# A change to a kernel

A Trainium2 kernel in Tile for eight cores. Each change is traced through the code before it is run; then its result is given, and at the end why.

## The inputs

From the reference program:

~~~python
kernel_name = 'mk_seq_postln_d1_jaxref_r8_bbdcb9'
~~~

The reference program's inputs, by name, type and shape, before any split over the cores:

~~~text
L0_attn_x: bfloat16 [1, 1024, 256]
L0_attn_wq: bfloat16 [2048, 256]
L0_attn_wk: bfloat16 [512, 256]
L0_attn_wv: bfloat16 [512, 256]
L0_attn_wo: bfloat16 [256, 2048]
L0_attn_q_gamma: bfloat16 [128]
L0_attn_k_gamma: bfloat16 [128]
L0_ffn_sw1: bfloat16 [2, 256, 176]
L0_ffn_sb1: bfloat16 [2, 176]
L0_ffn_sw2: bfloat16 [2, 176, 256]
L0_ffn_sb2: bfloat16 [2, 256]
L0_ffn_rw1: bfloat16 [32, 256, 176]
L0_ffn_rb1: bfloat16 [32, 176]
L0_ffn_rw2: bfloat16 [32, 176, 256]
L0_ffn_rb2: bfloat16 [32, 256]
L0_ffn_router_w: bfloat16 [256, 32]
L0_ffn_router_b: bfloat16 [32]
~~~

## The kernel

This version passes the check below.

~~~python
from contextlib import ExitStack
import concourse.bass as bass
import concourse.tile as tile
from concourse import mybir
BF = mybir.dt.bfloat16
F16 = mybir.dt.float16
F32 = mybir.dt.float32
ACT = mybir.ActivationFunctionType
ALU = mybir.AluOpType
AX = mybir.AxisListType
ENG = mybir.EngineType
T = 1024
D = 256
HD = 128
NB = 8
NE = 32
HID = 176
RT = 44
NT = 47
CAP = 50.0
EPS_QK = 1e-6
EPS_LN = 1e-5
GROUPS = [list(range(8))]
ORDER = [3, 7, 6, 5, 4, 2, 1, 0]
def input_shard_spec():
    r = ("core_a", "core_b", "hbm")
    kv = ("core_a", "core_b")
    return {
        "L0_attn_wq": (r, None),
        "L0_attn_wk": (kv, None),
        "L0_attn_wv": (kv, None),
        "L0_attn_wo": (None, r),
    }
def kernel(tc, ins, outs):
    nc = tc.nc
    x = ins["L0_attn_x"][0]
    wq, wk, wv, wo = (ins["L0_attn_" + n] for n in ("wq", "wk", "wv", "wo"))
    qg, kg = ins["L0_attn_q_gamma"], ins["L0_attn_k_gamma"]
    sw1, sb1, sw2, sb2 = (ins["L0_ffn_" + n] for n in ("sw1", "sb1", "sw2", "sb2"))
    rw1, rb1, rw2, rb2 = (ins["L0_ffn_" + n] for n in ("rw1", "rb1", "rw2", "rb2"))
    rtw, rtb = ins["L0_ffn_router_w"], ins["L0_ffn_router_b"]
    out = outs[0][0]
    mm = nc.tensor.matmul
    act = nc.scalar.activation
    V = nc.vector
    G = nc.gpsimd
    S = nc.sync
    with ExitStack() as top:
        cp = top.enter_context(tc.sbuf_pool(name="const", bufs=1))
        wp = top.enter_context(tc.sbuf_pool(name="work", bufs=2))
        sp = top.enter_context(tc.sbuf_pool(name="small", bufs=4))
        x_sb = cp.tile([128, NB, D], BF, name="x_sb")
        wqk_sb = cp.tile([128, 4, D], BF, name="wqk_sb")
        wo_sb = cp.tile([128, 2, D], BF, name="wo_sb")
        gam = cp.tile([128, 2], BF, name="gam")
        x_own = cp.tile([128, D], BF, name="x_own")
        xr = x.rearrange("(b p) d -> p b d", p=128)
        S.dma_start(out=x_sb[:, 0:2, :], in_=xr[:, 0:2, :])
        nc.scalar.dma_start(out=wqk_sb[:, 2, :], in_=wk[:, :])
        S.dma_start(out=x_sb[:, 2:4, :], in_=xr[:, 2:4, :])
        nc.scalar.dma_start(out=wqk_sb[:, 0:2, :], in_=wq.rearrange("(h p) d -> p h d", p=128))
        S.dma_start(out=x_sb[:, 4:6, :], in_=xr[:, 4:6, :])
        nc.scalar.dma_start(out=wqk_sb[:, 3, :], in_=wv[:, :])
        S.dma_start(out=x_sb[:, 6:8, :], in_=xr[:, 6:8, :])
        S.dma_start(out=gam[:, 0:1], in_=qg.rearrange("(p o) -> p o", o=1))
        S.dma_start(out=gam[:, 1:2], in_=kg.rearrange("(p o) -> p o", o=1))
        S.dma_start(out=wo_sb[:], in_=wo.rearrange("(c p) h -> p c h", p=128))
        pid = S.partition_id()
        S.dma_start(out=x_own[:], in_=x.rearrange("(p s) d -> s p d", s=8)[bass.ds(pid, 1), :, :].rearrange("o p d -> (o p) d"))
        b1m = cp.tile([128, 3, 128], BF, name="b1m")
        G.memset(b1m[:], 0.0)
        rbt = rb1.rearrange("e h -> (e h)").rearrange("(t p) -> t p", p=128)
        for r in range(4):
            for v in range(3):
                t0 = 16 * v + 4 * r
                if t0 < RT:
                    S.dma_start(out=b1m[32 * r:32 * r + 4, v, :], in_=rbt[t0:t0 + 4, :])
        sbf = sb1.rearrange("e h -> (e h)")
        S.dma_start(out=b1m[96:98, 2, :], in_=sbf[0:256].rearrange("(t p) -> t p", p=128))
        S.dma_start(out=b1m[98:99, 2, 0:96], in_=sbf[256:352].rearrange("(o p) -> o p", o=1))
        b2r = cp.tile([32, D], BF, name="b2r")
        S.dma_start(out=b2r[:], in_=rb2[:, :])
        b2s = cp.tile([2, D], BF, name="b2s")
        S.dma_start(out=b2s[:], in_=sb2[:, :])
        rw_b = cp.tile([128, 2, NE], BF, name="rw_b")
        S.dma_start(out=rw_b[:], in_=rtw.rearrange("(k p) e -> p k e", p=128))
        rb_b = cp.tile([1, NE], BF, name="rb_b")
        S.dma_start(out=rb_b[:], in_=rtb.rearrange("(o e) -> o e", o=1))
        w1 = cp.tile([128, 2, NE * HID], BF, name="w1")
        w1s = cp.tile([128, 2, 2 * HID], BF, name="w1s")
        w2 = cp.tile([128, NT, D], BF, name="w2")
        w1v = w1.rearrange("p k (e h) -> p k e h", h=HID)
        r1v = rw1.rearrange("e (k p) h -> p k e h", p=128)
        for k in range(2):
            S.dma_start(out=w1s[:, k, :].rearrange("p (e h) -> p e h", h=HID),
                        in_=sw1.rearrange("e (k p) h -> p k e h", p=128)[:, k, :, :])
        for e0 in range(0, NE, 16):
            for k in range(2):
                S.dma_start(out=w1v[:, k, e0:e0 + 16, :], in_=r1v[:, k, e0:e0 + 16, :])
        s2v = sw2.rearrange("e r d -> (e r) d")
        S.dma_start(out=w2[:, 44:46, :], in_=s2v[0:256, :].rearrange("(t p) d -> p t d", p=128))
        S.dma_start(out=w2[0:96, 46, :], in_=s2v[256:352, :])
        r2v = rw2.rearrange("e r d -> (e r) d").rearrange("(t p) d -> p t d", p=128)
        for t0 in range(0, RT, 11):
            S.dma_start(out=w2[:, t0:t0 + 11, :], in_=r2v[:, t0:t0 + 11, :])
        id_b = cp.tile([128, 128], BF, name="id_b")
        id_h = cp.tile([128, 128], F16, name="id_h")
        id_f = cp.tile([128, 128], F32, name="id_f")
        maskl = cp.tile([128, 128], BF, name="maskl")
        maskp = cp.tile([128, 128], F16, name="maskp")
        ones_b = cp.tile([128, 128], BF, name="ones_b")
        ind = cp.tile([128, 4, 128], BF, name="ind")
        sel = cp.tile([128, 3, 4, 128], BF, name="sel")
        sel_f = sel.rearrange("p v c q -> p v (c q)")
        rw_f = cp.tile([128, 2, NE], F32, name="rw_f")
        rb_f = cp.tile([1, NE], F32, name="rb_f")
        gg = cp.tile([128, 1], F32, name="gg")
        epsq = cp.tile([128, 1], F32, name="epsq")
        epsk = cp.tile([128, 1], F32, name="epsk")
        epsl = cp.tile([128, 1], F32, name="epsl")
        half2 = cp.tile([2, 128], BF, name="half2")
        ones_f = cp.tile([1, 128], F32, name="ones_f")
        warm = cp.tile([128, 512], BF, name="warm")
        xT = cp.tile([128, 2, T], BF, name="xT")
        wT = cp.tile([128, 2, 4, 128], BF, name="wT")
        woT = cp.tile([128, 2, D], BF, name="woT")
        qT = cp.tile([128, 2, T], BF, name="qT")
        kT = cp.tile([128, T], BF, name="kT")
        v_sb = cp.tile([128, NB, 128], BF, name="v_sb")
        cq = cp.tile([128, 2, NB], F32, name="cq")
        recv = cp.tile([128, 8, D], BF, name="recv")
        def affine(o, pattern, cmp, fill, base, cm):
            G.affine_select(out=o, in_=o, pattern=pattern, compare_op=cmp, fill=fill, base=base, channel_multiplier=cm)
        def sel_pieces():
            for r in range(4):
                yield ind[32 * r:32 * r + 4], [[1, 4], [0, 128]], ALU.is_equal, 0.0, 0, -1
            for r in range(4):
                o = sel_f[32 * r:32 * r + 32]
                yield o, [[2048, 3], [1, 512]], ALU.is_ge, 0.0, 512 * r, -HID
                yield o, [[-2048, 3], [-1, 512]], ALU.is_ge, 0.0, HID - 1 - 512 * r, HID
        with tc.collective(replica_groups=GROUPS, shared_outs=[recv[:]], sems=1) as cc, \
                tc.manual_schedule(engines={ENG.PE, ENG.Activation, ENG.DVE, ENG.Pool}), ExitStack() as work:
            V.memset(warm[:], 0.0)
            V.memset(id_b[:], 1.0)
            V.memset(epsq[:], EPS_QK * HD * CAP * CAP)
            V.memset(epsk[:], EPS_QK)
            V.memset(epsl[:], EPS_LN)
            V.memset(maskl[:], 0.0)
            V.memset(maskp[:], 0.0)
            V.memset(ones_b[:], 1.0)
            V.memset(id_h[:], 1.0)
            V.memset(id_f[:], 1.0)
            V.memset(half2[:], 0.5)
            V.memset(ones_f[:], 1.0)
            affine(id_b[:], [[-1, 128]], ALU.is_equal, 0.0, 0, 1)
            affine(id_h[:], [[-1, 128]], ALU.is_equal, 0.0, 0, 1)
            affine(maskl[:], [[-1, 128]], ALU.is_ge, -1e30, 0, 1)
            affine(maskp[:], [[-1, 128]], ALU.is_ge, -1000.0, 0, 1)
            affine(id_f[:], [[-1, 128]], ALU.is_equal, 0.0, 0, 1)
            G.memset(ind[:], 1.0)
            G.memset(sel[:], 1.0)
            pieces = sel_pieces()
            def acopy(o, i):
                act(o, i, ACT.Copy)
            nc.scalar.preload_act_table_set("natural_log_exp_and_others")
            pre = tc.psum_pool(name="pp", bufs=1)
            pp = pre.__enter__()
            def pbank(shape, dt):
                return pp.tile(shape, dt, name="b", bufs=6)
            wps = pp.tile([128, 512], F32, name="k", bufs=2)
            for _ in range(4):
                mm(wps[:], lhsT=warm[:, 0:128], rhs=warm[:], start=True, stop=True)
            sqk = cp.tile([128, T], BF, name="sqk")
            sqq = cp.tile([128, 2, T], BF, name="sqq")
            lnk = cp.tile([128, T], F32, name="lnk")
            rkb = cp.tile([128, T], F32, name="rkb")
            lnq = cp.tile([128, 2, NB], F32, name="lnq")
            def x_transpose(b0, copy):
                ps = pbank([128, 2, 256], BF)
                for k in range(2):
                    for j in range(2):
                        nc.tensor.transpose(ps[:, k, 128 * j:128 * j + 128], x_sb[:, b0 + j, 128 * k:128 * k + 128], id_b[:])
                copy(xT[:, :, 128 * b0:128 * b0 + 256], ps[:])
            def w_transpose(j0, n, copy):
                ps = pbank([128, 2, n, 128], BF)
                for k in range(2):
                    for j in range(n):
                        nc.tensor.transpose(ps[:, k, j, :], wqk_sb[:, j0 + j, 128 * k:128 * k + 128], id_b[:])
                copy(wT[:, :, j0:j0 + n, :], ps[:])
            def cs(c):
                return slice(512 * c, 512 * c + 512)
            def proj(c, j):
                ps = pp.tile([128, 512], F32, name="k", bufs=2) if j == 2 else pbank([128, 512], F32)
                for k in range(2):
                    mm(ps[:], lhsT=wT[:, k, j, :], rhs=xT[:, k, cs(c)], start=(k == 0), stop=(k == 1))
                return ps
            def k_sum(c):
                ps = pbank([128, 512], F32)
                mm(ps[:], lhsT=ones_b[:], rhs=sqk[:, cs(c)], start=True, stop=True)
                return ps
            def k_ln(c):
                act(lnk[:, cs(c)], ss_ps[c][:], ACT.Ln, bias=epsk[:], scale=1.0 / HD)
            def k_exp(c):
                act(rkb[:, cs(c)], lnk[:, cs(c)], ACT.Exp, scale=-0.5)
            def k_scale(c):
                V.scalar_tensor_tensor(kT[:, cs(c)], k_ps[c][:], gg[:], rkb[:, cs(c)], op0=ALU.mult, op1=ALU.mult)
            def q_square(c, h, eng):
                eng.tensor_tensor(sqq[:, h, cs(c)], qT[:, h, cs(c)], qT[:, h, cs(c)], op=ALU.mult)
            def q_ss(c, h):
                for j in range(4 * c, 4 * c + 4):
                    mm(ss_q[:, h, j:j + 1], lhsT=sqq[:, h, 128 * j:128 * j + 128], rhs=ones_b[:, 0:1], start=True, stop=True)
            k_ps, ss_ps = {}, {}
            x_transpose(0, V.tensor_copy)
            w_transpose(2, 1, V.tensor_copy)
            x_transpose(2, acopy)
            w_transpose(0, 2, V.tensor_copy)
            x_transpose(4, V.tensor_copy)
            x_transpose(6, V.tensor_copy)
            k_ps[0] = proj(0, 2)
            act(sqk[:, cs(0)], k_ps[0][:], ACT.Square)
            w_transpose(3, 1, V.tensor_copy)
            V.tensor_tensor(gg[:], gam[:, 0:1], gam[:, 1:2], op=ALU.mult)
            q00 = proj(0, 0)
            V.tensor_copy(qT[:, 0, cs(0)], q00[:])
            q_square(0, 0, G)
            k_ps[1] = proj(1, 2)
            act(sqk[:, cs(1)], k_ps[1][:], ACT.Square)
            q01 = proj(0, 1)
            V.tensor_copy(qT[:, 1, cs(0)], q01[:])
            q_square(0, 1, G)
            ss_ps[0] = k_sum(0)
            k_ln(0)
            q10 = proj(1, 0)
            acopy(qT[:, 0, cs(1)], q10[:])
            q11 = proj(1, 1)
            V.tensor_copy(qT[:, 1, cs(1)], q11[:])
            ss_ps[1] = k_sum(1)
            k_exp(0)
            k_ln(1)
            q_square(1, 0, V)
            q_square(1, 1, V)
            k_exp(1)
            k_scale(0)
            v_ps = [pbank([128, 4, 128], F32), pbank([128, 4, 128], F32)]
            def v_proj(c):
                for j in range(4 * c, 4 * c + 4):
                    for k in range(2):
                        mm(v_ps[c][:, j % 4, :], lhsT=xT[:, k, 128 * j:128 * j + 128], rhs=wT[:, k, 3, :], start=(k == 0), stop=(k == 1))
            ss_q = pbank([128, 2, NB], F32)
            v_proj(0)
            q_ss(0, 0)
            q_ss(0, 1)
            q_ss(1, 0)
            q_ss(1, 1)
            act(lnq[:], ss_q[:], ACT.Ln, bias=epsq[:], scale=CAP * CAP)
            act(cq[:], lnq[:], ACT.Exp, scale=-0.5)
            nc.scalar.preload_act_table(ACT.Tanh)
            k_scale(1)
            v_proj(1)
            for c in range(2):
                V.tensor_copy(v_sb[:, 4 * c:4 * c + 4, :], v_ps[c][:])
            ps = pbank([128, 2, 2, 128], BF)
            for h in range(2):
                for c in range(2):
                    nc.tensor.transpose(ps[:, h, c, :], wo_sb[:, c, 128 * h:128 * h + 128], id_b[:])
            V.tensor_copy(woT[:].rearrange("p h d -> p (h d)"), ps[:].rearrange("p h c d -> p (h c d)"))
            pre.__exit__(None, None, None)
            pa = work.enter_context(tc.psum_pool(name="pa", bufs=1))
            def bank(name, shape, dt):
                return pa.tile(shape, dt, name=name, bufs=2 if name == "tp" else 1)
            for _ in range(4):
                affine(*next(pieces))
            (rsem,) = cc.sems
            total = 0
            st = {}
            def scores(i, h):
                n = 128 * (i + 1)
                if h == 0:
                    st[i] = dict(t=wp.tile([128, 2, T], F16, name="t_", bufs=4))
                s = pa.tile([128, T], F32, name="s", bufs=2)
                for c0 in range(0, n, 512):
                    c1 = min(n, c0 + 512)
                    mm(s[:, c0:c1], lhsT=qT[:, h, 128 * i:128 * i + 128], rhs=kT[:, c0:c1], start=True, stop=True)
                mm(s[:, n - 128:n], lhsT=id_b[:], rhs=maskl[:], start=False, stop=True, skip_group_check=True)
                act(st[i]["t"][:, h, 0:n], s[:, 0:n], ACT.Tanh, scale=cq[:, h, i:i + 1])
            def rowmax(i):
                n = 128 * (i + 1)
                t_ = st[i]["t"]
                m = st[i]["m"] = sp.tile([128, 2], F32, name="m")
                src, w, f = t_, n, 0
                while w >= 256 and f < 3:
                    dst = wp.tile([128, 2, w // 2], F16, name="fold%d" % f)
                    V.tensor_tensor(dst[:], src[:, :, 0:w // 2], src[:, :, w // 2:w], op=ALU.max)
                    src, w, f = dst, w // 2, f + 1
                V.tensor_reduce(m[:], src[:, :, 0:w], axis=AX.X, op=ALU.max, negate=True)
            def shift(i):
                n = 128 * (i + 1)
                t_, m = st[i]["t"], st[i]["m"]
                V.tensor_scalar(t_[:, 0, 0:n], t_[:, 0, 0:n], m[:, 0:1], None, op0=ALU.add)
                if i >= 2:
                    G.tensor_scalar(t_[:, 1, 0:n], t_[:, 1, 0:n], 1.0, m[:, 1:2], op0=ALU.mult, op1=ALU.add)
                else:
                    V.tensor_scalar(t_[:, 1, 0:n], t_[:, 1, 0:n], m[:, 1:2], None, op0=ALU.add)
            def probs(i, h):
                d = st[i]
                if h == 0:
                    d["p"] = wp.tile([128, 2, NB, 128], BF, name="pT", bufs=3)
                for j0 in range(0, i + 1, 4):
                    j1 = min(i + 1, j0 + 4)
                    tp = bank("tp", [128, 4, 128], F32)
                    for j in range(j0, j1):
                        mm(tp[:, j - j0, :], lhsT=d["t"][:, h, 128 * j:128 * j + 128], rhs=id_h[:], start=True, stop=(j < i))
                        if j == i:
                            mm(tp[:, j - j0, :], lhsT=maskp[:], rhs=id_h[:], start=False, stop=True)
                    act(d["p"][:, h, j0:j1, :], tp[:, 0:j1 - j0, :], ACT.Exp, scale=CAP)
            def pv(i):
                d = st[i]
                d["o"] = bank("o", [128, 260], F32)
                for j in range(i + 1):
                    mm(d["o"][:, 0:256], lhsT=v_sb[:, j, :], rhs=d["p"][:, :, j, :], start=(j == 0), stop=(j == i))
                for h in range(2):
                    for j in range(i + 1):
                        mm(d["o"][:, 256 + h:257 + h], lhsT=d["p"][:, h, j, :], rhs=ones_b[:, 0:1], start=(j == 0), stop=(j == i))
            def out_t(i):
                d = st[i]
                d["oT"] = wp.tile([128, 2, 128], BF, name="oT")
                V.tensor_copy(d["oT"][:].rearrange("p h q -> p (h q)"), d["o"][:, 0:256])
                d["rs"] = sp.tile([128, 2], F32, name="rs")
                V.reciprocal(d["rs"][:], d["o"][:, 256:258])
            def out_p(i):
                d = st[i]
                pr = bank("misc", [128, 2, D], F32)
                for h in range(2):
                    mm(pr[:, h, :], lhsT=d["oT"][:, h, :], rhs=woT[:, h, :], start=True, stop=True)
                tmp = wp.tile([128, D], F32, name="tmp")
                V.tensor_scalar(tmp[:], pr[:, 0, :], d["rs"][:, 0:1], None, op0=ALU.mult)
                part = wp.tile([128, D], BF, name="part", bufs=8)
                V.scalar_tensor_tensor(part[:], pr[:, 1, :], d["rs"][:, 1:2], tmp[:], op0=ALU.mult, op1=ALU.add)
                return cc.remote_dma_broadcast_einops(recv[16 * i:16 * i + 16], part[:], remote_sem=rsem, rearrange="R (a S) c -> S a R c")
            def nth(k):
                return ORDER[k] if 0 <= k < NB else None
            for k in range(NB + 3):
                pt, pm, pe, po = nth(k), nth(k - 1), nth(k - 2), nth(k - 3)
                if pe is not None:
                    probs(pe, 0)
                if pt is not None:
                    scores(pt, 0)
                if po is not None:
                    pv(po)
                if pe is not None:
                    probs(pe, 1)
                if pt is not None:
                    scores(pt, 1)
                if pm is not None:
                    rowmax(pm)
                if po is not None:
                    out_t(po)
                if pm is not None:
                    shift(pm)
                if po is not None:
                    total += out_p(po)
                if k >= 1:
                    for pc in [p for _, p in zip(range(2), pieces)]:
                        affine(*pc)
            nc.scalar.preload_act_table_set("natural_log_exp_and_others")
            G.tensor_copy(rw_f[:], rw_b[:])
            G.tensor_copy(rb_f[:], rb_b[:])
            cc.wait_inc(rsem, total, acquire=[recv[:]])
        def layernorm(src_ps, dst):
            bs = sp.tile([128, 6], F32, name="bs")
            V.bn_stats(bs[:], src_ps)
            mv = sp.tile([128, 2], F32, name="mv")
            V.bn_aggr(mv[:], bs[:])
            lnv = sp.tile([128, 1], F32, name="lnv")
            act(lnv[:], mv[:, 1:2], ACT.Ln, bias=epsl[:])
            rstd = sp.tile([128, 1], F32, name="rstd")
            act(rstd[:], lnv[:], ACT.Exp, scale=-0.5)
            V.tensor_scalar(dst, src_ps, mv[:, 0:1], rstd[:], op0=ALU.subtract, op1=ALU.mult)
        with tc.psum_pool(name="pb", bufs=1) as pb, tc.manual_schedule(engines={ENG.PE, ENG.Activation, ENG.DVE}):
            def bank(shape, dt):
                return pb.tile(shape, dt, name="bank", bufs=7)
            acc = pb.tile([128, D], F32, name="y")
            mm(acc[:], lhsT=id_b[:], rhs=x_own[:], start=True, stop=False)
            for r in range(8):
                mm(acc[:], lhsT=id_b[:], rhs=recv[:, r, :], start=False, stop=(r == 7))
            x1 = cp.tile([128, D], F32, name="x1")
            layernorm(acc[:], x1[:])
            xt_ps = bank([128, 2, 128], F32)
            for k in range(2):
                nc.tensor.transpose(xt_ps[:, k, :], x1[:, 128 * k:128 * k + 128], id_f[:])
            xf = cp.tile([128, 2, 128], F32, name="xf")
            xb = cp.tile([128, 2, 128], BF, name="xb")
            act(xb[:], xt_ps[:], ACT.Copy)
            V.tensor_copy(xf[:], xt_ps[:])
            hr = cp.tile([128, 48, 128], BF, name="hr")
            hg = cp.tile([128, RT, 128], BF, name="hg")
            hps = {}
            def bias(us):
                for u in us:
                    v, r = divmod(u, 4)
                    hps[u] = bank([128, 4, 128], F32)
                    mm(hps[u][:], lhsT=b1m[32 * r:32 * r + 4, v, :], rhs=ind[32 * r:32 * r + 4], start=True, stop=False, skip_group_check=True)
            def up(u):
                nt = 4 if u < 11 else 3
                for c in range(nt):
                    t = 4 * u + c
                    if u < 11:
                        src, c0, mr = w1, 128 * t, 128
                    else:
                        src, c0 = w1s, 128 * c
                        mr = min(128, 2 * HID - c0)
                    for k in range(2):
                        mm(hps[u][0:mr, c, :], lhsT=src[:, k, c0:c0 + mr], rhs=xb[:, k, :], start=False, stop=(k == 1), skip_group_check=True)
                act(hr[:, 4 * u:4 * u + nt, :], hps[u][:, 0:nt, :], ACT.Relu, scale=1.0 if u < 11 else 0.5)
            gps = {}
            def gates(us):
                for u in us:
                    gps[u] = bank([128, 4, 128], F32)
                for c in range(4):
                    for u in us:
                        v, r = divmod(u, 4)
                        mm(gps[u][:, c, :], lhsT=sel[32 * r:32 * r + 32, v, c, :], rhs=gT[32 * r:32 * r + 32, :], start=True, stop=True)
            def gate_mul(u):
                V.tensor_tensor(hg[:, 4 * u:4 * u + 4, :], hr[:, 4 * u:4 * u + 4, :], gps[u][:], op=ALU.mult)
            def down(u, last=False):
                nt = 4 if u < 11 else 3
                for c in range(nt):
                    t = 4 * u + c
                    rows = 96 if t == 46 else 128
                    src = hg if u < 11 else hr
                    mm(y[:], lhsT=src[0:rows, t, :], rhs=w2[0:rows, t, :], start=False, stop=(last and c == nt - 1))
            lg = bank([128, NE], F32)
            mm(lg[:], lhsT=ones_f[:], rhs=rb_f[:], start=True, stop=False)
            for k in range(2):
                mm(lg[:], lhsT=xf[:, k, :], rhs=rw_f[:, k, :], start=False, stop=(k == 1))
            y = pb.tile([128, D], F32, name="y")
            bias([11, 0, 1, 2])
            mm(y[:], lhsT=half2[:], rhs=b2s[:], start=True, stop=False)
            up(11)
            mm(y[:], lhsT=id_f[:], rhs=x1[:], start=False, stop=False)
            v8 = sp.tile([128, 8], F32, name="v8")
            V.max(out=v8[:], in_=lg[:])
            ls = sp.tile([128, NE], F32, name="ls")
            V.tensor_scalar(ls[:], lg[:], v8[:, 0:1], None, op0=ALU.subtract)
            t6 = sp.tile([128, 1], F32, name="t6")
            V.tensor_tensor(t6[:], v8[:, 5:6], v8[:, 0:1], op=ALU.subtract)
            up(0)
            ex = sp.tile([128, NE], F32, name="ex")
            act(ex[:], ls[:], ACT.Exp)
            gw = sp.tile([128, NE], F32, name="gw")
            gs = sp.tile([128, 1], F32, name="gs")
            V.scalar_tensor_tensor(gw[:], ls[:], t6[:], ex[:], op0=ALU.is_ge, op1=ALU.mult, accum_out=gs[:])
            gr = sp.tile([128, 1], F32, name="gr")
            V.reciprocal(gr[:], gs[:])
            g4 = sp.tile([128, 4, NE], BF, name="g4")
            V.tensor_scalar(g4[:], gw[:].unsqueeze(1).to_broadcast([128, 4, NE]), gr[:], None, op0=ALU.mult)
            up(1)
            up(2)
            down(11)
            gt_ps = bank([128, 128], BF)
            nc.tensor.transpose(gt_ps[:], g4[:].rearrange("p a b -> p (a b)"), id_b[:])
            gT = cp.tile([128, 128], BF, name="gT")
            V.tensor_copy(gT[:], gt_ps[:])
            bias([3, 4, 5, 6])
            for u in (3, 4, 5, 6):
                up(u)
            gates([0, 1, 2])
            mm(y[:], lhsT=gT[0:32, :], rhs=b2r[:], start=False, stop=False)
            bias([7, 8, 9, 10])
            for u in (0, 1, 2):
                gate_mul(u)
            up(7)
            up(8)
            down(0)
            up(9)
            down(1)
            up(10)
            down(2)
            gates([3, 4, 5, 6])
            for u in (3, 4, 5, 6):
                gate_mul(u)
            down(3)
            down(4)
            gates([7, 8, 9, 10])
            for u in (7, 8, 9, 10):
                gate_mul(u)
            for u in (5, 6, 7, 8, 9):
                down(u)
            down(10, last=True)
            o_fin = cp.tile([128, D], BF, name="o_fin")
            layernorm(y[:], o_fin[:])
        allo = cp.tile([128, 8, D], BF, name="allo")
        with tc.collective(replica_groups=GROUPS, shared_outs=[allo[:]], sems=1) as cc:
            (rs2,) = cc.sems
            inc = cc.remote_dma_broadcast_einops(allo[:], o_fin[:], remote_sem=rs2, repeat="R p f -> S p R f")
            cc.wait_inc(rs2, inc, acquire=[allo[:]])
        S.dma_start(out=out.rearrange("(p s) d -> p s d", s=8), in_=allo[:])
~~~

## The check

Each version is built for the chip and then run in the instruction-level simulator with its race detector on. The run must end, and the outputs must be finite and agree with the reference within bounds. A version can fail by a data race, a semaphore race, a deadlock, NaN or inf, wrong values, a read of memory that it has not written, or a refusal by the build. The simulator fills memory that was never written with NaN and refuses most reads of bytes that still belong to an earlier tile. Tile gives a tile its slot at its first write; tiles of one tag take their slots in the order in which the code first writes them, while other ready work may be reordered; a deadlock over slots is found when the kernel is built.

## Change 1, to the kernel above

~~~diff
--- before.py
+++ after.py
@@ -67,25 +67,13 @@
         S.dma_start(out=wo_sb[:], in_=wo.rearrange("(c p) h -> p c h", p=128))
         pid = S.partition_id()
         S.dma_start(out=x_own[:], in_=x.rearrange("(p s) d -> s p d", s=8)[bass.ds(pid, 1), :, :].rearrange("o p d -> (o p) d"))
-        b1m = cp.tile([128, 3, 128], BF, name="b1m")
-        G.memset(b1m[:], 0.0)
-        rbt = rb1.rearrange("e h -> (e h)").rearrange("(t p) -> t p", p=128)
-        for r in range(4):
-            for v in range(3):
-                t0 = 16 * v + 4 * r
-                if t0 < RT:
-                    S.dma_start(out=b1m[32 * r:32 * r + 4, v, :], in_=rbt[t0:t0 + 4, :])
-        sbf = sb1.rearrange("e h -> (e h)")
-        S.dma_start(out=b1m[96:98, 2, :], in_=sbf[0:256].rearrange("(t p) -> t p", p=128))
-        S.dma_start(out=b1m[98:99, 2, 0:96], in_=sbf[256:352].rearrange("(o p) -> o p", o=1))
-        b2r = cp.tile([32, D], BF, name="b2r")
-        S.dma_start(out=b2r[:], in_=rb2[:, :])
+        rw_b = cp.tile([128, 2, NE], BF, name="rw_b")
+        rb_b = cp.tile([1, NE], BF, name="rb_b")
+        b1_b = cp.tile([128, 48], BF, name="b1_b")
+        b2x = cp.tile([128, D], BF, name="b2x")
         b2s = cp.tile([2, D], BF, name="b2s")
-        S.dma_start(out=b2s[:], in_=sb2[:, :])
-        rw_b = cp.tile([128, 2, NE], BF, name="rw_b")
-        S.dma_start(out=rw_b[:], in_=rtw.rearrange("(k p) e -> p k e", p=128))
-        rb_b = cp.tile([1, NE], BF, name="rb_b")
-        S.dma_start(out=rb_b[:], in_=rtb.rearrange("(o e) -> o e", o=1))
+        G.memset(b2x[:], 0.0)
+        G.memset(b1_b[:], 0.0)
         w1 = cp.tile([128, 2, NE * HID], BF, name="w1")
         w1s = cp.tile([128, 2, 2 * HID], BF, name="w1s")
         w2 = cp.tile([128, NT, D], BF, name="w2")
@@ -94,32 +82,34 @@
         for k in range(2):
             S.dma_start(out=w1s[:, k, :].rearrange("p (e h) -> p e h", h=HID),
                         in_=sw1.rearrange("e (k p) h -> p k e h", p=128)[:, k, :, :])
-        for e0 in range(0, NE, 16):
-            for k in range(2):
-                S.dma_start(out=w1v[:, k, e0:e0 + 16, :], in_=r1v[:, k, e0:e0 + 16, :])
+        for k in range(2):
+            S.dma_start(out=w1v[:, k, :, :], in_=r1v[:, k, :, :])
         s2v = sw2.rearrange("e r d -> (e r) d")
         S.dma_start(out=w2[:, 44:46, :], in_=s2v[0:256, :].rearrange("(t p) d -> p t d", p=128))
         S.dma_start(out=w2[0:96, 46, :], in_=s2v[256:352, :])
-        r2v = rw2.rearrange("e r d -> (e r) d").rearrange("(t p) d -> p t d", p=128)
-        for t0 in range(0, RT, 11):
-            S.dma_start(out=w2[:, t0:t0 + 11, :], in_=r2v[:, t0:t0 + 11, :])
+        S.dma_start(out=rw_b[:], in_=rtw.rearrange("(k p) e -> p k e", p=128))
+        S.dma_start(out=rb_b[:], in_=rtb.rearrange("(o e) -> o e", o=1))
+        r2v = rw2.rearrange("e r d -> (e r) d").rearrange("(p t) d -> p t d", t=RT)
+        for t0 in range(0, RT, 22):
+            S.dma_start(out=w2[:, t0:t0 + 22, :], in_=r2v[:, t0:t0 + 22, :])
+        S.dma_start(out=b1_b[:, 0:RT], in_=rb1.rearrange("e h -> (e h)").rearrange("(p t) -> p t", t=RT))
+        sbf = sb1.rearrange("e h -> (e h)")
+        S.dma_start(out=b1_b[:, 44:46], in_=sbf[0:256].rearrange("(t p) -> p t", p=128))
+        S.dma_start(out=b1_b[0:96, 46:47], in_=sbf[256:352].rearrange("(p o) -> p o", o=1))
+        S.dma_start(out=b2x.rearrange("(e r) d -> e r d", r=4)[:, 0, :], in_=rb2[:, :])
+        S.dma_start(out=b2s[:], in_=sb2[:, :])
         id_b = cp.tile([128, 128], BF, name="id_b")
         id_h = cp.tile([128, 128], F16, name="id_h")
-        id_f = cp.tile([128, 128], F32, name="id_f")
         maskl = cp.tile([128, 128], BF, name="maskl")
         maskp = cp.tile([128, 128], F16, name="maskp")
         ones_b = cp.tile([128, 128], BF, name="ones_b")
-        ind = cp.tile([128, 4, 128], BF, name="ind")
-        sel = cp.tile([128, 3, 4, 128], BF, name="sel")
-        sel_f = sel.rearrange("p v c q -> p v (c q)")
-        rw_f = cp.tile([128, 2, NE], F32, name="rw_f")
-        rb_f = cp.tile([1, NE], F32, name="rb_f")
+        zsel = cp.tile([128, 240], BF, name="zsel")
+        b1 = cp.tile([128, 48], F32, name="b1")
         gg = cp.tile([128, 1], F32, name="gg")
         epsq = cp.tile([128, 1], F32, name="epsq")
         epsk = cp.tile([128, 1], F32, name="epsk")
         epsl = cp.tile([128, 1], F32, name="epsl")
         half2 = cp.tile([2, 128], BF, name="half2")
-        ones_f = cp.tile([1, 128], F32, name="ones_f")
         warm = cp.tile([128, 512], BF, name="warm")
         xT = cp.tile([128, 2, T], BF, name="xT")
         wT = cp.tile([128, 2, 4, 128], BF, name="wT")
@@ -131,14 +121,7 @@
         recv = cp.tile([128, 8, D], BF, name="recv")
         def affine(o, pattern, cmp, fill, base, cm):
             G.affine_select(out=o, in_=o, pattern=pattern, compare_op=cmp, fill=fill, base=base, channel_multiplier=cm)
-        def sel_pieces():
-            for r in range(4):
-                yield ind[32 * r:32 * r + 4], [[1, 4], [0, 128]], ALU.is_equal, 0.0, 0, -1
-            for r in range(4):
-                o = sel_f[32 * r:32 * r + 32]
-                yield o, [[2048, 3], [1, 512]], ALU.is_ge, 0.0, 512 * r, -HID
-                yield o, [[-2048, 3], [-1, 512]], ALU.is_ge, 0.0, HID - 1 - 512 * r, HID
-        with tc.collective(replica_groups=GROUPS, shared_outs=[recv[:]], sems=1) as cc, \
+        with tc.collective(replica_groups=GROUPS, shared_outs=[recv[:]], sems=2) as cc, \
                 tc.manual_schedule(engines={ENG.PE, ENG.Activation, ENG.DVE, ENG.Pool}), ExitStack() as work:
             V.memset(warm[:], 0.0)
             V.memset(id_b[:], 1.0)
@@ -149,17 +132,12 @@
             V.memset(maskp[:], 0.0)
             V.memset(ones_b[:], 1.0)
             V.memset(id_h[:], 1.0)
-            V.memset(id_f[:], 1.0)
             V.memset(half2[:], 0.5)
-            V.memset(ones_f[:], 1.0)
             affine(id_b[:], [[-1, 128]], ALU.is_equal, 0.0, 0, 1)
             affine(id_h[:], [[-1, 128]], ALU.is_equal, 0.0, 0, 1)
             affine(maskl[:], [[-1, 128]], ALU.is_ge, -1e30, 0, 1)
             affine(maskp[:], [[-1, 128]], ALU.is_ge, -1000.0, 0, 1)
-            affine(id_f[:], [[-1, 128]], ALU.is_equal, 0.0, 0, 1)
-            G.memset(ind[:], 1.0)
-            G.memset(sel[:], 1.0)
-            pieces = sel_pieces()
+            G.memset(zsel[:], 0.0)
             def acopy(o, i):
                 act(o, i, ACT.Copy)
             nc.scalar.preload_act_table_set("natural_log_exp_and_others")
@@ -268,10 +246,8 @@
             pa = work.enter_context(tc.psum_pool(name="pa", bufs=1))
             def bank(name, shape, dt):
                 return pa.tile(shape, dt, name=name, bufs=2 if name == "tp" else 1)
-            for _ in range(4):
-                affine(*next(pieces))
-            (rsem,) = cc.sems
-            total = 0
+            V.tensor_reduce(zsel[:, 112:128], id_b[:].rearrange("p (r a) -> p a r", a=16), axis=AX.X, op=ALU.max)
+            total = {s_: 0 for s_ in cc.sems}
             st = {}
             def scores(i, h):
                 n = 128 * (i + 1)
@@ -327,7 +303,7 @@
                 V.tensor_copy(d["oT"][:].rearrange("p h q -> p (h q)"), d["o"][:, 0:256])
                 d["rs"] = sp.tile([128, 2], F32, name="rs")
                 V.reciprocal(d["rs"][:], d["o"][:, 256:258])
-            def out_p(i):
+            def out_p(i, sem):
                 d = st[i]
                 pr = bank("misc", [128, 2, D], F32)
                 for h in range(2):
@@ -336,7 +312,7 @@
                 V.tensor_scalar(tmp[:], pr[:, 0, :], d["rs"][:, 0:1], None, op0=ALU.mult)
                 part = wp.tile([128, D], BF, name="part", bufs=8)
                 V.scalar_tensor_tensor(part[:], pr[:, 1, :], d["rs"][:, 1:2], tmp[:], op0=ALU.mult, op1=ALU.add)
-                return cc.remote_dma_broadcast_einops(recv[16 * i:16 * i + 16], part[:], remote_sem=rsem, rearrange="R (a S) c -> S a R c")
+                return cc.remote_dma_broadcast_einops(recv[:, i, :], part[:], remote_sem=sem, rearrange="R (a S) c -> S (R a) c")
             def nth(k):
                 return ORDER[k] if 0 <= k < NB else None
             for k in range(NB + 3):
@@ -358,70 +334,67 @@
                 if pm is not None:
                     shift(pm)
                 if po is not None:
-                    total += out_p(po)
-                if k >= 1:
-                    for pc in [p for _, p in zip(range(2), pieces)]:
-                        affine(*pc)
+                    sem = cc.sems[1 if k == NB + 2 else 0]
+                    total[sem] += out_p(po, sem)
             nc.scalar.preload_act_table_set("natural_log_exp_and_others")
-            G.tensor_copy(rw_f[:], rw_b[:])
-            G.tensor_copy(rb_f[:], rb_b[:])
-            cc.wait_inc(rsem, total, acquire=[recv[:]])
-        def layernorm(src_ps, dst):
-            bs = sp.tile([128, 6], F32, name="bs")
-            V.bn_stats(bs[:], src_ps)
-            mv = sp.tile([128, 2], F32, name="mv")
-            V.bn_aggr(mv[:], bs[:])
-            lnv = sp.tile([128, 1], F32, name="lnv")
-            act(lnv[:], mv[:, 1:2], ACT.Ln, bias=epsl[:])
-            rstd = sp.tile([128, 1], F32, name="rstd")
-            act(rstd[:], lnv[:], ACT.Exp, scale=-0.5)
-            V.tensor_scalar(dst, src_ps, mv[:, 0:1], rstd[:], op0=ALU.subtract, op1=ALU.mult)
-        with tc.psum_pool(name="pb", bufs=1) as pb, tc.manual_schedule(engines={ENG.PE, ENG.Activation, ENG.DVE}):
-            def bank(shape, dt):
-                return pb.tile(shape, dt, name="bank", bufs=7)
-            acc = pb.tile([128, D], F32, name="y")
+            G.tensor_copy(b1[:, 0:RT], b1_b[:, 0:RT])
+            G.tensor_scalar(b1[:, RT:NT], b1_b[:, RT:NT], 0.5, 0.0, op0=ALU.mult, op1=ALU.add)
+            work.close()
+            pb = work.enter_context(tc.psum_pool(name="pb", bufs=1))
+            def bank(shape, dt, name="up", bufs=5):
+                return pb.tile(shape, dt, name=name, bufs=bufs)
+            acc = pb.tile([128, D], F32, name="y", bufs=1)
             mm(acc[:], lhsT=id_b[:], rhs=x_own[:], start=True, stop=False)
-            for r in range(8):
-                mm(acc[:], lhsT=id_b[:], rhs=recv[:, r, :], start=False, stop=(r == 7))
+            for g, blocks in enumerate((ORDER[:-1], ORDER[-1:])):
+                sem = cc.sems[g]
+                cc.wait_inc(sem, total[sem], acquire=[recv[:, i, :] for i in blocks])
+                for i in blocks:
+                    mm(acc[:], lhsT=zsel[:, 112 - 16 * i:240 - 16 * i], rhs=recv[:, i, :], start=False, stop=(i == ORDER[-1]))
+            def ln_stats(src_ps):
+                bs = sp.tile([128, 6], F32, name="bs")
+                V.bn_stats(bs[:], src_ps)
+                mv = sp.tile([128, 2], F32, name="mv")
+                V.bn_aggr(mv[:], bs[:])
+                lnv = sp.tile([128, 1], F32, name="lnv")
+                act(lnv[:], mv[:, 1:2], ACT.Ln, bias=epsl[:])
+                rstd = sp.tile([128, 1], F32, name="rstd")
+                act(rstd[:], lnv[:], ACT.Exp, scale=-0.5)
+                return mv[:, 0:1], rstd[:]
+            def ln_apply(dst, src_ps, stats):
+                V.tensor_scalar(dst, src_ps, stats[0], stats[1], op0=ALU.subtract, op1=ALU.mult)
             x1 = cp.tile([128, D], F32, name="x1")
-            layernorm(acc[:], x1[:])
-            xt_ps = bank([128, 2, 128], F32)
-            for k in range(2):
-                nc.tensor.transpose(xt_ps[:, k, :], x1[:, 128 * k:128 * k + 128], id_f[:])
-            xf = cp.tile([128, 2, 128], F32, name="xf")
-            xb = cp.tile([128, 2, 128], BF, name="xb")
-            act(xb[:], xt_ps[:], ACT.Copy)
-            V.tensor_copy(xf[:], xt_ps[:])
+            xhl = cp.tile([128, 2, D], BF, name="xhl")
+            xt = cp.tile([128, 2, 2, 128], BF, name="xt")
+            stats = ln_stats(acc[:])
+            ln_apply(xhl[:, 0, :], acc[:], stats)
+            ln_apply(x1[:], acc[:], stats)
+            V.tensor_tensor(xhl[:, 1, :], x1[:], xhl[:, 0, :], op=ALU.subtract)
+            def x1_transpose(v):
+                ps = bank([128, 2, 128], BF, "rt", 2)
+                for k in range(2):
+                    nc.tensor.transpose(ps[:, k, :], xhl[:, v, 128 * k:128 * k + 128], id_b[:])
+                act(xt[:, v], ps[:], ACT.Copy)
             hr = cp.tile([128, 48, 128], BF, name="hr")
             hg = cp.tile([128, RT, 128], BF, name="hg")
-            hps = {}
-            def bias(us):
-                for u in us:
-                    v, r = divmod(u, 4)
-                    hps[u] = bank([128, 4, 128], F32)
-                    mm(hps[u][:], lhsT=b1m[32 * r:32 * r + 4, v, :], rhs=ind[32 * r:32 * r + 4], start=True, stop=False, skip_group_check=True)
-            def up(u):
+            w1t = w1.rearrange("p k (m t) -> p k t m", t=RT)
+            def up(u, eng):
                 nt = 4 if u < 11 else 3
+                ps = bank([128, 4, 128], F32)
                 for c in range(nt):
                     t = 4 * u + c
-                    if u < 11:
-                        src, c0, mr = w1, 128 * t, 128
+                    mr = 96 if t == 46 else 128
+                    for k in range(2):
+                        lhsT = w1t[:, k, t, :] if u < 11 else w1s[:, k, 128 * c:128 * c + mr]
+                        mm(ps[0:mr, c, :], lhsT=lhsT, rhs=xt[:, 0, k, :], start=(k == 0), stop=(k == 1))
+                for c in range(nt):
+                    t = 4 * u + c
+                    mr = 96 if t == 46 else 128
+                    if eng is V:
+                        V.tensor_scalar(hr[0:mr, t, :], ps[0:mr, c, :], b1[0:mr, t:t + 1], 0.0, op0=ALU.add, op1=ALU.max)
                     else:
-                        src, c0 = w1s, 128 * c
-                        mr = min(128, 2 * HID - c0)
-                    for k in range(2):
-                        mm(hps[u][0:mr, c, :], lhsT=src[:, k, c0:c0 + mr], rhs=xb[:, k, :], start=False, stop=(k == 1), skip_group_check=True)
-                act(hr[:, 4 * u:4 * u + nt, :], hps[u][:, 0:nt, :], ACT.Relu, scale=1.0 if u < 11 else 0.5)
-            gps = {}
-            def gates(us):
-                for u in us:
-                    gps[u] = bank([128, 4, 128], F32)
-                for c in range(4):
-                    for u in us:
-                        v, r = divmod(u, 4)
-                        mm(gps[u][:, c, :], lhsT=sel[32 * r:32 * r + 32, v, c, :], rhs=gT[32 * r:32 * r + 32, :], start=True, stop=True)
+                        act(hr[0:mr, t, :], ps[0:mr, c, :], ACT.Relu, bias=b1[0:mr, t:t + 1], scale=1.0 if u < 11 else 0.5)
             def gate_mul(u):
-                V.tensor_tensor(hg[:, 4 * u:4 * u + 4, :], hr[:, 4 * u:4 * u + 4, :], gps[u][:], op=ALU.mult)
+                V.tensor_tensor(hg[:, 4 * u:4 * u + 4, :], hr[:, 4 * u:4 * u + 4, :], gT[:].unsqueeze(1).to_broadcast([128, 4, 128]), op=ALU.mult)
             def down(u, last=False):
                 nt = 4 if u < 11 else 3
                 for c in range(nt):
@@ -429,66 +402,66 @@
                     rows = 96 if t == 46 else 128
                     src = hg if u < 11 else hr
                     mm(y[:], lhsT=src[0:rows, t, :], rhs=w2[0:rows, t, :], start=False, stop=(last and c == nt - 1))
-            lg = bank([128, NE], F32)
-            mm(lg[:], lhsT=ones_f[:], rhs=rb_f[:], start=True, stop=False)
-            for k in range(2):
-                mm(lg[:], lhsT=xf[:, k, :], rhs=rw_f[:, k, :], start=False, stop=(k == 1))
-            y = pb.tile([128, D], F32, name="y")
-            bias([11, 0, 1, 2])
-            mm(y[:], lhsT=half2[:], rhs=b2s[:], start=True, stop=False)
-            up(11)
-            mm(y[:], lhsT=id_f[:], rhs=x1[:], start=False, stop=False)
+            x1_transpose(0)
+            up(11, None)
+            up(0, V)
+            x1_transpose(1)
+            up(1, None)
+            lg = bank([128, NE], F32, "rt", 2)
+            for v in range(2):
+                for k in range(2):
+                    mm(lg[:], lhsT=xt[:, v, k, :], rhs=rw_b[:, k, :], start=(v == 0 and k == 0), stop=False)
+            mm(lg[:], lhsT=ones_b[0:1, :], rhs=rb_b[:], start=False, stop=True)
             v8 = sp.tile([128, 8], F32, name="v8")
             V.max(out=v8[:], in_=lg[:])
             ls = sp.tile([128, NE], F32, name="ls")
             V.tensor_scalar(ls[:], lg[:], v8[:, 0:1], None, op0=ALU.subtract)
             t6 = sp.tile([128, 1], F32, name="t6")
             V.tensor_tensor(t6[:], v8[:, 5:6], v8[:, 0:1], op=ALU.subtract)
-            up(0)
             ex = sp.tile([128, NE], F32, name="ex")
             act(ex[:], ls[:], ACT.Exp)
+            up(2, None)
             gw = sp.tile([128, NE], F32, name="gw")
             gs = sp.tile([128, 1], F32, name="gs")
             V.scalar_tensor_tensor(gw[:], ls[:], t6[:], ex[:], op0=ALU.is_ge, op1=ALU.mult, accum_out=gs[:])
             gr = sp.tile([128, 1], F32, name="gr")
             V.reciprocal(gr[:], gs[:])
-            g4 = sp.tile([128, 4, NE], BF, name="g4")
-            V.tensor_scalar(g4[:], gw[:].unsqueeze(1).to_broadcast([128, 4, NE]), gr[:], None, op0=ALU.mult)
-            up(1)
-            up(2)
+            g4 = sp.tile([128, NE, 4], BF, name="g4")
+            V.tensor_scalar(g4[:], gw[:].unsqueeze(2).to_broadcast([128, NE, 4]), gr[:], None, op0=ALU.mult)
+            up(3, V)
+            y = pb.tile([128, D], F32, name="y", bufs=1)
+            for v in range(2):
+                mm(y[:], lhsT=id_b[:], rhs=xhl[:, v, :], start=(v == 0), stop=False)
             down(11)
-            gt_ps = bank([128, 128], BF)
-            nc.tensor.transpose(gt_ps[:], g4[:].rearrange("p a b -> p (a b)"), id_b[:])
+            up(4, None)
+            gt_ps = bank([128, 128], BF, "rt", 2)
+            nc.tensor.transpose(gt_ps[:], g4[:].rearrange("p e r -> p (e r)"), id_b[:])
             gT = cp.tile([128, 128], BF, name="gT")
-            V.tensor_copy(gT[:], gt_ps[:])
-            bias([3, 4, 5, 6])
-            for u in (3, 4, 5, 6):
-                up(u)
-            gates([0, 1, 2])
-            mm(y[:], lhsT=gT[0:32, :], rhs=b2r[:], start=False, stop=False)
-            bias([7, 8, 9, 10])
-            for u in (0, 1, 2):
+            act(gT[:], gt_ps[:], ACT.Copy)
+            up(5, V)
+            up(6, None)
+            mm(y[:], lhsT=gT[:], rhs=b2x[:], start=False, stop=False)
+            for u in (0, 1, 2, 3):
                 gate_mul(u)
-            up(7)
-            up(8)
+            up(7, V)
             down(0)
-            up(9)
             down(1)
-            up(10)
+            up(8, None)
             down(2)
-            gates([3, 4, 5, 6])
-            for u in (3, 4, 5, 6):
+            down(3)
+            for u in (4, 5, 6):
                 gate_mul(u)
-            down(3)
+            up(9, V)
             down(4)
-            gates([7, 8, 9, 10])
+            up(10, None)
             for u in (7, 8, 9, 10):
                 gate_mul(u)
+            mm(y[:], lhsT=half2[:], rhs=b2s[:], start=False, stop=False)
             for u in (5, 6, 7, 8, 9):
                 down(u)
             down(10, last=True)
             o_fin = cp.tile([128, D], BF, name="o_fin")
-            layernorm(y[:], o_fin[:])
+            ln_apply(o_fin[:], y[:], ln_stats(y[:]))
         allo = cp.tile([128, 8, D], BF, name="allo")
         with tc.collective(replica_groups=GROUPS, shared_outs=[allo[:]], sems=1) as cc:
             (rs2,) = cc.sems
~~~

### Trace

1. The diff in order.
 - Loads: `b1m`, `b2r` are dropped; `b1_b` [128,48], `b2x` [128,256] are zeroed by Pool and then filled by DMA. `w1` loads in two DMAs, and `w2` rows 0..5631 load as `(p t)` with t=44.
 - Constants: `id_f`, `ind`, `sel`, `rw_f`, `rb_f`, `ones_f` go; `zsel` [128,240] and `b1` F32 [128,48] come.
 - Collective: `sems=2`, `total` becomes a dict, and each block lands in `recv[:, i, :]` with `S (R a) c`.
 - Pools: `work.close()` closes `pa`, then `pb` opens inside the collective with tags `up` (5), `rt` (2), `y` (1).
 - x1: `xhl` (high and low bf16), `xt` [128,2,2,128]; the residual and router use both halves.
 - FFN: `up` uses strided `w1t`, bias goes into the evacuation, the gate is one `gT`, and the order of `up`, `gate_mul` and `down` is new.

2. Removed names: are any still read? `id_f` was read by the F32 transpose and the residual matmul, both gone. `ones_f`, `rw_f`, `rb_f` were read only by the old `lg`. `ind`, `sel`, `pieces` lose all uses, including `next(pieces)` and the loop under `if k >= 1`. `half2` and `b2s` remain, both written. Closed.

3. Hidden index mapping. `rb1` flat has 32*176 = 5632 = 128*44 elements. `b1_b[p,t]` holds index 44p+t. `w1t[:, k, t, m]` is column 44m+t of `w1`, and `w1v` fills that column as e*176+h, the same flat index. `w2[p,t]` holds row 44p+t. First t=0, m=0 gives 0; middle t=21, m=64 gives 2837; last t=43, m=127 gives 5631. All three agree. The expert is (44p+t)//176 = p//4 for every t below 44, so one gate column serves all tiles.

4. Gate. `g4` [128,NE,4] flattens to 4e+r, so after the transpose `gT[4e+r]` is gate e, matching p//4. `gate_mul` multiplies [128,4,128] of `hr` by `gT` repeated over four tiles. For the second bias, `b2x` viewed `(e r) d` at r=0 puts `rb2[e]` on partition 4e, and Pool's memset leaves 0 elsewhere. The sum over partitions is therefore gate e times `rb2[e]`, counted once. Is a partition step of 4 legal there? The Trainium skill's DMA page says the DGE takes the partition from dim 0 only and objects to whole-partition steps in later dims; here the step is in dim 0. A compute engine reads `b2x[:]` whole, at one row per step. Tile orders the memset before the DMA.

5. Shared expert. `b1_b[:, 44:46]` takes sb1 0..255 by `(t p)`, and `b1_b[0:96, 46:47]` the last 96. `G.tensor_scalar(b1[:, RT:NT], ..., 0.5, 0.0` halves them, and `up(11, None)` computes relu(0.5*in + 0.5*b). That is half of relu(in+b), as before. Rows 96..127 of column 46 come from the memset. Column 47 of `b1` is never written; the largest t read is 46. `hr[0:96, 46]` is written and `down` reads `rows = 96`. Closed.

6. `zsel`. Memset to 0, then `V.tensor_reduce(zsel[:, 112:128], ...)` of id_b viewed `p a r` gives 1 where p%16 == a. Max over exact 0 and 1 loses nothing in bf16 and is not an accumulating sum. Slice `112 - 16 * i:240 - 16 * i`: i=7 gives 0..128, i=3 gives 64..192, i=0 gives 112..240, all inside 240. Output row m = 16i+a sums recv partitions 16R+a over R.

7. Does that match what arrives? Sender R's row a*8+S of block i goes to core S, partition 16R+a, column block i. Token 128i+8a+S is row p=16i+a of `x_own` under `(p s)`. It agrees, and rows from eight senders are disjoint. Each `recv[:, i, :]` is filled on all 128 partitions by 8 senders times 16 rows, so matmul reads no unwritten NaN. The rank-dependent offset is now in partitions; how the builder lowers it is not printed.

8. Semaphores. k=3..9 send blocks 3,7,6,5,4,2,1 on `cc.sems[0]`; k=10 = NB+2 sends block 0 on `cc.sems[1]`. The waits use `total[sem]` for `ORDER[:-1]` and `ORDER[-1:]`, the same partition of blocks. No increment of block 0 can satisfy the first wait. Could block 0 land while PE reads the others? Yes, but in other bytes of `recv`. Both waits follow every send in program order, so no core waits before it has sent. Closed.

9. PSUM space. An `up` tile is 4*128*4 = 2048 bytes, one bank; 5+2+1 = 8 banks. `pa` held 4+2+1+1 = 8 and is closed first by `work.close()`, after which the same ExitStack takes `pb`. `acc` and `y` share one slot: `y` is first written after `up(3, V)`, and the last reader of `acc` is `ln_apply(x1[:], ...)`, earlier on VectorE. The `rt` order is ps0, ps1, `lg`, `gt_ps`; `lg` needs `act(xt[:, 0])`, `gt_ps` needs `act(xt[:, 1])`, both earlier and independent.

10. Deadlock over `up` slots with fixed queue orders. Order 11,0,1,2,3,4,...,10. up4 reuses 11's (ScalarE, early); up5 reuses 0's (VectorE, before `V.max`); up6 reuses 1's; up7 reuses 2's, whose ScalarE readers follow `ex`, fed by `lg`, which PE issued before up2. up8 reuses 3's; up9 4's; up10 5's, evacuated by VectorE before the first `gate_mul`. The transpose into `gt_ps` waits on `g4`, which needs only `lg` and earlier work. `gate_mul(6)` needs ScalarE's evacuation of up6, whose matmuls precede up7 on PE. `down(4)` needs gate 4, placed before up9's evacuation on VectorE; up10 follows `down(4)` on PE, and gates 7..10 come last. No cycle appears.

11. Accumulation bits. In `up`, each c runs k=0 with start and k=1 before the next c starts. The Trainium skill's PSUM page says `first_mm` clears bits over the bank but not data, so finished columns survive. `acc` starts at `x_own` and stops at block 0. `y` starts at v=0 and stops in `down(10, last=True)`; other groups lie in other banks.

12. Operand legality. GpSimd's new ops touch only SBUF. VectorE's `tensor_scalar` reads one PSUM tensor with an F32 pointer. `lg`'s operands are all bf16, `ones_b[0:1, :]` and `rb_b[:]` with K=1. Lhs step 44 elements is a free-dim step. Transposes of bf16 go to bf16 PSUM tiles with unit step and even length.

13. Precision. `xhl[:, 1, :]` is x1 minus its bf16 rounding, so high plus low carries about 16 bits; router weights are bf16 already. Top-6 choices and the residual stay near their F32 forms. FFN input is bf16 as `xb` was.

14. Weighing. No step ends in a failure. The riskiest new access is the two-stage read of `recv`, closed by `cc.wait_inc(sem, total[sem], acquire=[recv[:, i, :] for i in blocks])` with separate semaphores. What stays open is the builder's treatment of a rank-dependent partition offset and of the FFN inside the collective. The forecast is a pass.

Verdict before the run: it passes the check (chance of passing: 82 in 100).

### Result

The version passed the check.

## Why change 1 passed

A near version read memory that it had not written, or went out of bounds:

~~~text
concourse.bass_interp.WorkerFailure: Worker process crashed during simulation: 1 (exit code 1), 2 (exit code 1), 4 (exit code 1), 5 (exit code 1), 6 (exit code 1), 7 (exit code 1), 8 (exit code 1)
Worker 1 raised RuntimeError: Attempt to read data for sbuf tensor b1_b_123 (id: 13) accessed memory that's partially uninitialized
(The other workers' errors are in this exception's `raised`, and on stderr.)
~~~

From that version to this one:

~~~diff
--- before.py
+++ after.py
@@ -74,4 +74,5 @@
         b2s = cp.tile([2, D], BF, name="b2s")
         G.memset(b2x[:], 0.0)
+        G.memset(b1_b[:], 0.0)
         w1 = cp.tile([128, 2, NE * HID], BF, name="w1")
         w1s = cp.tile([128, 2, 2 * HID], BF, name="w1s")
~~~

The easiest place to break was `b1_b`, a [128,48] tile that three DMAs fill only in part: `b1_b[:, 0:RT]` covers columns 0 to 43 on all partitions, `b1_b[:, 44:46]` columns 44 and 45, and `b1_b[0:96, 46:47]` only partitions 0 to 95 of column 46. Partitions 96 to 127 of column 46 get no DMA.

They are read all the same: `G.tensor_scalar(b1[:, RT:NT], b1_b[:, RT:NT], 0.5, 0.0, ...)` takes columns 44 to 46 on all 128 partitions. The only line that writes those 32 elements is `G.memset(b1_b[:], 0.0)`.

The near version differs by that one line, and its message names `b1_b_123` as "partially uninitialized". The message does not name the reading instruction; it can only be the `G.tensor_scalar`, since the only other reader, `G.tensor_copy(b1[:, 0:RT], b1_b[:, 0:RT])`, stays within the filled columns. The rule for this read, that `G.tensor_scalar` must touch only written bytes, comes from the check and the message.

The unwritten values would not have reached the result: `up(11, None)` uses `b1[0:mr, t:t + 1]` with `mr` 96 at t=46. Column 47 is zeroed in `b1_b` and never copied to `b1`.

On a chip. No chip run of this version is shown, and a pass in the simulator leaves that open.

The trace in hindsight. Step 5 decided it: "Rows 96..127 of column 46 come from the memset" is the line the near version lacks. Step 10 holds: `ex` on ScalarE follows up(1)'s evacuation, but PE issues up(1) before `lg`, so it belongs to the "earlier work" that the step names. Step 7 leaves the rank-dependent partition offset, and step 14 the FFN inside the collective, to builder behaviour not printed; the pass settles both for the simulator. One step is false: step 8 says "Both waits follow every send in program order, so no core waits before it has sent". As called here, `cc.wait_inc` declares a count and itself holds no engine; the matmuls that read `recv` wait on PE, and may do so while this core's last send is still to come. No deadlock follows, because the PE work that the sends need is issued before those matmuls.

To carry over. When a tile is filled by several partial DMAs and then read whole by one compute instruction, list the partitions and columns no DMA covers and find the line that writes them first.
